# A change to a kernel

A Trainium2 kernel in raw Bass. Each change is traced through the code before it is run; then its result is given, and at the end why.

## The inputs

The reference program's inputs, by name, type and shape:

~~~text
L0_attn_hidden_states: float32 [4, 1024, 256]
L0_attn_Wq: float32 [256, 256]
L0_attn_Wk: float32 [256, 128]
L0_attn_Wv: float32 [256, 128]
L0_attn_Wo: float32 [256, 256]
L0_ffn_w1: float32 [1024, 256]
L0_ffn_b1: float32 [1024]
L0_ffn_w2: float32 [256, 1024]
L0_ffn_b2: float32 [256]
~~~

## The kernel

This version passes the check below. Parts that the changes do not touch are left out, as marked.

~~~python
from contextlib import ExitStack
import concourse.bass as bass
from concourse import mybir
F32 = mybir.dt.float32
F32R = mybir.dt.float32r
BF16 = mybir.dt.bfloat16
I32 = mybir.dt.int32
ALU = mybir.AluOpType
ACT = mybir.ActivationFunctionType
AX_X = mybir.AxisListType.X
RMAX = bass.bass_isa.ReduceOp.max
P = 128
# ... lines 13 to 20 left out
def kernel_program(nc, x, Wq, Wk, Wv, Wo, w1, b1, w2, b2, out):
    B, S, D = x.shape
    F = w1.shape[0]
    T = S // P
    NC = S // CH
    KD = D // P
    FT = F // P
    H, HD = 16, D // 16
    KVH = Wk.shape[1] // HD
    REP = H // KVH
    QT = H * HD // P
    HT = P // HD
    NQ = 4
    NPART = 6
    QPART = [0, 1, 2, 0, 1, 0]
    KPART = [0, 0, 0, 1, 1, 2]
# ... lines 37 to 41 left out
    STEPS = [(c, g, kb) for c in range(NC) for g in range(H // NQ) for kb in range(TC * (c + 1))]
    NSTEP = len(STEPS)
    NG = NC * H // NQ
# ... lines 45 to 50 left out
    def has_local(i):
        c, _, kb = STEPS[i]
        return TC * c <= kb + 1 < TC * (c + 1)
    def spans(i):
        c, _, kb = STEPS[i]
# ... lines 56 to 59 left out
    with ExitStack() as ctx:
        def sb(name, shape, dt=F32):
            return ctx.enter_context(nc.sbuf_tensor(name, shape, dt))
        def named(names, group):
            for n in names.split():
                group.append(ctx.enter_context(nc.semaphore(n)))
            return group[-len(names.split()):]
        ident = sb("ident", [P, P])
        ones = sb("ones", [P, P])
        before = sb("before", [P, P], BF16)
        after = sb("after", [P, P], BF16)
# ... lines 71 to 74 left out
        wqkv_lo = sb("wqkv_lo", [P, KD, NW], F32R)
# ... lines 76 to 79 left out
        thr = sb("thr", [P, 2, 2])
        bound = sb("bound", [P, 8])
# ... lines 82 to 129 left out
        def set_up():
            with ExitStack() as own:
                def tile(name, shape, dt=F32):
                    return own.enter_context(nc.sbuf_tensor("s_" + name, shape, dt))
                w1_nat = tile("w1_nat", [P, T, D])
                w2_nat = tile("w2_nat", [P, KD, F])
                w_tmp = tile("w_tmp", [P, 2, T * D])
# ... lines 137 to 142 left out
                def w_columns():
                    for lo, heads in ((0, NQ), (P, NQ), (D, NQ // REP)):
                        for at in range(lo, lo + P, heads * HD):
                            src, parts = w_nat[:, :, at:at + heads * HD], [w[:, :, at:at + heads * HD] for w in (wqkv_hi, wqkv_lo)]
                            yield src.rearrange("p k (h d) -> p k h d", d=HD), [w.rearrange("p k (d h) -> p k h d", d=HD) for w in parts]
                    yield w_nat[:, :, D + P:NW], [w[:, :, D + P:NW] for w in (wqkv_hi, wqkv_lo)]
                with nc.Block(no_gpsimd_drain=True) as block:
                    @block.sync
                    def _(sp):
                        sp.dma_start(w1_nat[:, :, :], w1.rearrange("(t p) d -> p t d", p=P)).then_inc(w1_in, 16)
                        sp.dma_start(w2_nat[:, :, :], w2.rearrange("(t p) f -> p t f", p=P)).then_inc(w2_in, 16)
# ... lines 154 to 158 left out
                    def _(act):
# ... lines 160 to 164 left out
                        for n, (nat, s) in enumerate(((w1_nat, w1_in), (w2_nat, w2_in))):
                            act.wait_ge(s, 16)
                            flat = nat[:, :, :].rearrange("p a n -> p (a n)")
                            act.activation(w_tmp[:, n, :], flat, ACT.Abs, accum_out=wsum[:, n:n + 1]).then_inc(wabs_done, 1)
                        act.wait_ge(wqkv_in, 48)
# ... lines 170 to 175 stand in the diff
                                dst = w1T[:, n // 2, (n % 2) * CH:(n % 2 + 1) * CH]
# ... lines 177 to 184 stand in the diff
                        lk = link(pool, set_pool, [0])
                        for t, v in ((ident, 0.0), (ones, 1.0), (before, 1.0), (after, 1.0), (head_block, 1.0), (band, 1.0)):
                            last = pool.memset(t[tuple(slice(None) for _ in t.shape)], v)
# ... lines 188 to 194 left out
                        hb = head_block[:, :].rearrange("p (g d) -> p g d", d=HD)
                        select(hb, [[-HD, HT], [0, HD]], ALU.is_ge, 0, 1, 0.0)
                        select(hb, [[HD, HT], [0, HD]], ALU.is_ge, HD - 1, -1, 0.0)
                        select(band[:, 0, :], [[-1, P]], ALU.is_ge, HOPS - P, 1, 0.0)
                        select(band[:, 1, :], [[-1, P]], ALU.is_ge, HOPS, 1, 0.0)
                        select(band[:, 1, :], [[1, P]], ALU.is_ge, HOPS, -1, 0.0)
                        select(band[:, 2, :], [[1, P]], ALU.is_ge, HOPS - P, -1, 0.0)
# ... lines 202 to 204 left out
                            for r in range(REP):
                                last = pool.tensor_copy(wk_rep[:, k, :].rearrange("p (j r d) -> p j r d", j=KVH, r=REP)[:, :, r, :],
                                                        w_nat[:, k, D:D + P].rearrange("p (j d) -> p j d", j=KVH))
# ... lines 208 to 219 stand in the diff
                        dve.wait_ge(x_in, 16)
                        for k in range(0, T, 2):
                            layer_norm(dve, lk, k)
                        dve.wait_ge(wtotal_done, 1)
# ... lines 224 to 240 stand in the diff
                        dve.wait_ge(bound_ps_done, 2)
                        lk(dve.tensor_reduce(bound_row[:, 0:1], aux_ps[0:2, 0, P:2 * P], AX_X, ALU.max))
                        dve.tensor_scalar(bound_diag[:, :], ident[0:2, 0:2], bound_row[:, 0:1], None, ALU.mult).then_inc(bound_sum_done, 1)
                        for _ in pieces:
                            pass
                        dve.wait_ge(bound_ps_done, 3)
                        dve.tensor_reduce(bound[:, 4:5], aux_ps[:, 0, 2 * P:2 * P + 2], AX_X, ALU.max).then_inc(bound_max_done, 1)
                        dve.wait_ge(bound_root_done, 1)
                        lk(dve.tensor_scalar(bound[:, 6:7], bound[:, 5:6], 1.001 * D / HD ** 0.5, None, ALU.mult))
                        lk(dve.tensor_scalar(bound[:, 7:8], bound[:, 6:7], BOUND_MAX, None, ALU.is_le))
                        lk(dve.tensor_scalar(exact_flag[:, :], bound[:, 7:8], -1.0, 1.0, ALU.mult, ALU.add))
                        lk(dve.tensor_scalar(bound[:, 6:7], bound[:, 6:7], BOUND_MAX, -1.0, ALU.min, ALU.mult))
                        lk(dve.tensor_tensor(shift[:, :], bound[:, 6:7], bound[:, 7:8], ALU.mult))
                    @block.tensor
                    def _(pe):
# ... lines 256 to 265 left out
                        def bound_chain():
                            pe.wait_ge(gram_sum_done, 1)
                            pe.matmul(aux_ps[:, 0, 8:10], head_block[:, :], bound[:, 6:8], start=True, stop=True).then_inc(bound_ps_done, 1)
                            pe.wait_ge(bound_sum_done, 1)
                            pe.transpose(aux_ps[0:2, 0, P:2 * P], bound[:, 0:2], ident[:, :]).then_inc(bound_ps_done, 1)
                            pe.wait_ge(bound_sum_done, 2)
                            pe.matmul(aux_ps[:, 0, 2 * P:2 * P + 2], ones[0:2, :], bound_diag[:, :], start=True, stop=True).then_inc(bound_ps_done, 1)
                        for n in range(2 * KD * FT // TC):
                            if n == 4:
                                bound_chain()
                            if n in (0, 4):
                                pe.wait_ge(w2_sign_done if n else w1_sign_done, 1)
                            if n == 6:
                                pe.wait_ge(bound_max_done, 1)
                            dst = sc_ps[:, n, :] if n < 4 else (att_ps[:, n - 4, :] if n < 6 else aux_ps[:, n - 6, :])
                            for q in range(TC):
                                if n < 4:
                                    src = w1_nat[:, (n % 2) * TC + q, (n // 2) * P:(n // 2 + 1) * P]
                                else:
                                    f = 2 * (n - 4) + q // 2
                                    src = w2_nat[:, q % 2, f * P:(f + 1) * P]
                                last = pe.transpose(dst[:, q * P:(q + 1) * P], src, ident[:, :])
                            last.then_inc(wT_done, 1)
        def general_path():
            sems = []
            (dve_chain, pool_chain, aux_done, aux_free0, aux_free1, aux_first, x_in, xn_done, xT_done, dots_done,
# ... lines 292 to 294 left out
             pads_done) = named(
# ... lines 296 to 299 left out
                "g_max_row_done g_max_split g_max_in g_pads_done", sems)
            aux_free, stack_in = (aux_free0, aux_free1), (stack_in0, stack_in1)
            def clear_semaphores():
                with nc.Block(no_gpsimd_drain=True) as block:
                    @block.sync
                    def _(sp):
                        lo = min(s.num for s in sems)
                        assert [s.num for s in sems] == list(range(lo, lo + len(sems)))
                        sp.sem_clear(range(lo, lo + len(sems)))
            with ExitStack() as own:
# ... lines 310 to 314 left out
                k_parts = tile("k_parts", [P, 3, S], BF16)
# ... lines 316 to 339 left out
                count = tile("count", [P, T, 4])
# ... lines 341 to 344 left out
                with nc.Block(no_gpsimd_drain=True) as block:
                    @block.gpsimd
                    def _(pool):
# ... lines 348 to 355 left out
                        pool.memset(k_stack[KROWS:KROWS + 32, :, :], 1.0).then_inc(pads_done, 1)
                    @block.vector
                    def _(dve):
                        dve.wait_ge(pads_done, 1)
                    @block.tensor
                    def _(pe):
                        pe.wait_ge(pads_done, 1)
                    @block.scalar
                    def _(act):
                        act.wait_ge(pads_done, 1)
                    @block.sync
                    def _(sp):
                        sp.wait_ge(pads_done, 1)
                clear_semaphores()
                def row_maxima():
                    flat = [probs[:, i].rearrange("p a n -> p (a n)") for i in range(3)]
# ... lines 372 to 376 left out
                    with nc.Block(no_gpsimd_drain=True) as block:
                        @block.sync
                        def _(sp):
# ... lines 380 to 383 left out
                            sp.wait_ge(stack_in[1], 16 * NPART * H // NQ)
# ... lines 385 to 481 left out
                def turn(b, main, prep, prev, x_next):
# ... lines 483 to 504 left out
                    with nc.Block(no_gpsimd_drain=True) as block:
                        @block.sync
                        def _(sp):
# ... lines 508 to 528 left out
                            def spread_rden(n):
                                sp.wait_ge(rden_done, n + 1)
                                for m in norms[n][1]:
                                    for s in range(TC):
                                        src = rden[m * HT * TC + s:(m + 1) * HT * TC:TC, :]
# ... lines 534 to 588 left out
                        def _(pe):
# ... lines 590 to 650 left out
                            def scores(i, u):
                                c, g, kb = STEPS[i]
# ... lines 653 to 661 left out
                                if near > lo:
                                    first = 0 if has_tri(i) else kb + 1
# ... lines 664 to 668 left out
                            def values(i):
                                c, g, kb = STEPS[i]
# ... lines 671 to 698 left out
                        def _(act):
# ... lines 700 to 736 left out
                            def exps(i):
                                c, g, kb = STEPS[i]
# ... lines 739 to 760 left out
                            if main:
                                tail = jobs_at(NSTEP - 0.5, 999)
                                first = [j for j in tail if j[1] == "ffn_up"]
# ... lines 764 to 788 left out
                        def _(dve):
# ... lines 790 to 798 left out
                            def job(n, kind, *a):
                                bank, before_it = bank_of[n]
                                ps = aux_ps[:, bank, :]
                                if kind == "ffn_up":
# ... lines 803 to 808 left out
                                    else:
                                        lk(ins)
                                        dve.tensor_tensor(h_lo[:, f, :], whole, h_hi[:, f, :].bitcast(F32), ALU.subtract).then_inc(hid_split, 1)
                                elif kind == "ffn_down" and a[1]:
                                    t = a[0]
                                    dve.wait_ge(aux_done, n + 1)
                                    if prev or t >= TC:
                                        dve.wait_ge(y_done, t + 1 - (0 if prev else TC))
# ... lines 817 to 827 left out
                                elif kind == "transpose":
# ... lines 829 to 834 left out
                                    dve.tensor_tensor(xT_lo[:, k, c * CH:(c + 1) * CH], ps,
                                                      xT_hi[:, k, c * CH:(c + 1) * CH].bitcast(F32), ALU.subtract).then_inc(xT_done, 1)
                                    dve.wait_ge(xT_done, m + 1)
                                    dve.sem_inc(aux_free[bank], 1)
                                elif kind in ("k_proj", "q_proj"):
                                    first = KD * NC + (a[0] if kind == "k_proj" else NC + a[1] * QT + a[0])
# ... lines 841 to 843 left out
                                    dve.wait_ge(aux_first, first + 1)
# ... lines 845 to 862 left out
                            def normalise_x(t):
                                for k in (t, t + 1):
                                    dve.tensor_scalar(xn[:, k, :], xn[:, k, :], mv[:, k, 0:1], rstd[:, k:k + 1], ALU.subtract, ALU.mult).then_inc(xn_done, 1)
# ... lines 866 to 971 left out
                    turn(b, True, True, True, x[b + 1])
                turn(B - 1, True, False, True, None)
        def fast_path():
            sems = []
# ... lines 976 to 990 stand in the diff
                    def _(sp):
                        lo = min(s.num for s in sems)
                        assert [s.num for s in sems] == list(range(lo, lo + len(sems)))
                        sp.sem_clear(range(lo, lo + len(sems)))
            with ExitStack() as own:
# ... lines 996 to 1000 left out
                k_parts = tile("k_parts", [P, 3, S], BF16)
# ... lines 1002 to 1023 left out
                count = tile("count", [P, T, 4])
# ... lines 1025 to 1033 left out
                GROUPS = H // NQ
                NPROB, BEHIND = 4, 3
                SLOT = [0, 1, 2, 0, 1, 2, 0, 1]
                FREED_BY = {3: 0, 4: 1, 5: 2, 6: 3, 7: 4, NG: 6, NG + 1: 7, NG + 2: 5}
# ... lines 1038 to 1040 left out
                def jobs_of(main, prep, prev):
# ... lines 1042 to 1052 left out
                    if prep:
# ... lines 1054 to 1058 left out
                        jobs += [(s + 5 + c, "k_proj", c) for c in range(NC)]
# ... lines 1060 to 1070 left out
                def turn(b, main, prep, prev, x_next):
                    jobs = jobs_of(main, prep, prev)
                    n_prev = TC if prev else 0
                    norms = [(0, (0, 1))] * prev + [(NG // 2, (0, 1))]
                    if not prep:
                        norms += [(NG - H // NQ // 2, (0,)), (NG, (1,))]
                    spread_by = [16 * TC * sum(len(ms) for _, ms in norms[:n + 1]) for n in range(len(norms))]
                    own = int(prev)
                    S1 = C1 if main else -7
                    last_step = 23
                    def jobs_at(lo, hi):
                        return [(n,) + j[1:] for n, j in enumerate(jobs) if lo <= j[0] < hi]
                    bank_of, used = [], [0, 0]
                    for j in jobs:
                        if j[1] == "ffn_down" and j[3]:
                            bank_of.append(bank_of[-1])
                            continue
                        bank = sum(used) % 2
# ... lines 1089 to 1094 stand in the diff
                        part = [(k_parts[:, r, c * CH:(c + 1) * CH] if kind == "k_proj" else
                                 q_parts[:, a[0], r, c * CH:(c + 1) * CH]) for r in range(3)]
                        return j, (att_raw if j % 2 else resid)[:, :], part
                    with nc.Block(no_gpsimd_drain=True) as block:
                        @block.sync
# ... lines 1100 to 1108 stand in the diff
                                    sp.dma_start(q_stack[i * HD:(i + 1) * HD, SLOT[n % NG], :, :],
# ... lines 1110 to 1122 stand in the diff
                                    sp.wait_ge(sc_done, 2 * NSTEP)
                                sp.dma_start(k_stack[KROWS:KROWS + T, :, :], far.unsqueeze(1).to_broadcast([T, KVH, S])).then_inc(kstack_in, 16)
                            def att_group(n):
                                c, g = n // (H // NQ), n % (H // NQ)
                                sp.wait_ge(att_out, n + 1)
                                if g == 0 and (c == 1 or prev):
                                    sp.wait_ge(aux_done, 1 + [i for i, j in enumerate(jobs) if j[1] == "out_proj"][n_prev - 1 + c * TC])
                                h = g * NQ
                                for q in range(NQ):
                                    row = (h % HT + q) * HD
                                    sp.dma_start(attT[row:row + HD, h // HT, :], att_raw[32 * q:32 * q + HD, :]).then_inc(att_in, 16)
                                sp.dma_start(den[h * TC:(h + NQ) * TC, :], att_raw[HD:P:32, :]).then_inc(att_in, 16)
                            def spread_rden(n):
                                sp.wait_ge(rden_done, n + 1)
                                for m in norms[n][1]:
                                    for s in range(TC):
                                        src = rden[m * HT * TC + s:(m + 1) * HT * TC:TC, :]
                                        sp.dma_start(rden_bc[:, m, s * P:(s + 1) * P],
                                                     src.unsqueeze(1).to_broadcast([HT, HD, P])).then_inc(rden_in, 16)
                            if main:
                                xb = x[b].rearrange("(t p) d -> p t d", p=P)
                                ob = out[b].rearrange("(t p) d -> p t d", p=P)
                                if prev:
                                    xp = x[b - 1].rearrange("(t p) d -> p t d", p=P)
                                    op = out[b - 1].rearrange("(t p) d -> p t d", p=P)
                                    spread_rden(0)
# ... lines 1149 to 1155 stand in the diff
                                    sp.wait_ge(y_done, TC)
                                    sp.dma_start(op[:, TC:T, :], x_prev[:, :, :]).then_inc(y_out, 16)
                                att_group(1)
                                fill_q(5)
                                att_group(2)
                                fill_q(6)
                                att_group(3)
                                spread_rden(own)
                                fill_q(7)
                                x_end = TC if prep else T
                                if prep:
                                    fill_k(0)
                                    sp.wait_ge(aux_done, n_transposes[-1] + 1)
                                    sp.wait_ge(dots_done, T)
                                sp.dma_start(xn[:, 0:x_end, :], xb[:, 0:x_end, :]).then_inc(xres_in, 16)
                                att_group(4)
                                if prep:
                                    fill_q(NG + 2)
                                    fill_k(1)
                                sp.wait_ge(y_done, n_prev + TC)
                                sp.dma_start(ob[:, 0:TC, :], xn[:, 0:TC, :]).then_inc(y_out, 16)
                                att_group(5)
                                if prep:
                                    fill_q(NG)
                                    fill_k(2)
# ... lines 1181 to 1183 left out
                                if prep:
                                    fill_k(3)
                                    fill_q(NG + 1)
                                    fill_far()
                                att_group(7)
                                if prep:
                                    sp.wait_ge(att_in, 16 * (NQ + 1) * NG)
                                else:
                                    spread_rden(own + 2)
                                    for t in range(TC, T, 2):
                                        sp.wait_ge(y_done, n_prev + t + 2)
# ... lines 1195 to 1211 stand in the diff
                                bank, before_it = bank_of[n]
                                ps = aux_ps[:, bank, :]
                                if before_it and not (kind == "ffn_down" and a[1]):
# ... lines 1215 to 1243 left out
                                elif kind in ("k_proj", "q_proj"):
                                    m, c = a if kind == "q_proj" else (QT, a[0])
                                    pe.wait_ge(xT_done, KD * NC)
# ... lines 1247 to 1257 left out
                                elif kind == "mean_row":
                                    if main:
                                        pe.wait_ge(xsum_done, 1)
# ... lines 1261 to 1273 left out
                                elif kind == "far_rows":
                                    pe.wait_ge(landmark_done, 1)
                                    last = pe.transpose(ps[0:T, 0:P], landmark[:, :], ident[:, :])
                                last.then_inc(aux_done, 1)
# ... lines 1278 to 1285 stand in the diff
                                for hh in range(2):
                                    h = g * NQ + 2 * u + hh
                                    last = pe.matmul(sc_ps[:, 2 * u + hh, lo:CH], k_stack[0:KROWS + T, h // REP, kb * P:(kb + 1) * P],
                                                     q_stack[0:KROWS + T, SLOT[n], 2 * u + hh, lo:CH], start=True, stop=True)
                                last.then_inc(sc_done, 1)
                            def values(i):
                                c, g, kb = STEPS[i]
                                n = c * (H // NQ) + g
                                if kb == 0 and n >= 2:
                                    pe.wait_ge(att_out, n - 1)
                                pe.wait_ge(exp_done, 2 * (i + 1))
                                if has_tri(i):
                                    pe.wait_ge(tri_done, TRIS[i])
                                if has_local(i):
                                    pe.wait_ge(local_done, LOCALS[i])
                                lo = spans(i)[0]
                                for q in range(NQ):
                                    j = (g * NQ + q) // REP
                                    last = pe.matmul(att_ps[32 * q:32 * q + 32, n % 2, lo:CH], v_sb[:, kb, j * VW:j * VW + 32],
                                                     probs[:, i % NPROB, q, lo:CH], start=(kb == 0), stop=(kb == TC * (c + 1) - 1))
# ... lines 1306 to 1324 left out
                        def _(act):
                            def job(n, kind, *a):
                                bank, before_it = bank_of[n]
                                ps = aux_ps[:, bank, :]
                                if kind == "ffn_up":
# ... lines 1330 to 1335 left out
                                    if u == 0 and prev:
                                        act.wait_ge(y_out, 16)
# ... lines 1338 to 1345 left out
                                elif kind in ("k_proj", "q_proj"):
                                    dst = k_parts[:, 0, a[0] * CH:(a[0] + 1) * CH] if kind == "k_proj" else \
                                        q_parts[:, a[0], 0, a[1] * CH:(a[1] + 1) * CH]
# ... lines 1349 to 1355 stand in the diff
                                    if not main:
                                        act.wait_ge(pads_done, 1)
                                    for q in range(TC):
                                        t = a[0] * TC + q
                                        last = act.activation(v_sb[:, t, 0:KVH * VW].rearrange("p (j w) -> p j w", w=VW)[:, :, 0:HD],
                                                              ps[:, q * P:(q + 1) * P].rearrange("p (j d) -> p j d", d=HD), ACT.Copy)
# ... lines 1362 to 1370 left out
                            def exps(i):
                                c, g, kb = STEPS[i]
# ... lines 1373 to 1375 left out
                                for u in range(2):
                                    act.wait_ge(sc_done, 2 * i + u + 1)
                                    us = slice(2 * u, 2 * u + 2)
                                    act.activation(probs[:, i % NPROB, us, lo:CH], sc_ps[:, us, lo:CH], ACT.Exp,
                                                   bias=shift[:, 0:1], scale=HD ** -0.5).then_inc(exp_done, 1)
# ... lines 1381 to 1389 left out
                            if main:
                                tail = jobs_at(NSTEP - 0.5, 999)
                                first = [j for j in tail if j[1] == "ffn_up"]
# ... lines 1393 to 1400 left out
                        def _(pool):
                            def residual(t, u):
                                if u == 0 and prev:
                                    pool.wait_ge(xprev_in, 16)
                                if u == n_prev:
                                    pool.wait_ge(xres_in, 16)
                                pool.wait_ge(prod_done, u + 1)
                                x_tile = x_prev[:, t - TC, :] if u < n_prev else xn[:, t, :]
                                pool.tensor_tensor(x_tile, x_tile, gate[:, t % TC, :], ALU.add).then_inc(y_done, 1)
                            def split_rest(f, u):
                                pool.wait_ge(hi_done, u // 2 + 1 if main else u + 1)
                                pool.tensor_tensor(h_lo[:, f, :], hid[:, u % NHID, :], h_hi[:, f, :].bitcast(F32),
                                                   ALU.subtract).then_inc(hid_split_pool, 1)
                            def split_third(kind, *a):
                                j, rest, part = first_parts(kind, *a)
                                pool.wait_ge(kq_cast, j + 1)
                                pool.tensor_tensor(part[2], rest, part[1], ALU.subtract).then_inc(k_split if kind == "k_proj" else q_split, 1)
                            def causal(i):
                                c, _, kb = STEPS[i]
                                block_probs = probs[:, i % NPROB, :, (kb - TC * c) * P:(kb - TC * c + 1) * P]
                                pool.wait_ge(exp_done, 2 * (i + 1))
                                pool.affine_select(out=block_probs, in_=block_probs, compare_op=ALU.is_ge, fill=0.0, base=0,
                                                   pattern=[[0, NQ], [1, P]], channel_multiplier=-1).then_inc(tri_done, 1)
                            def local(i):
                                c, _, kb = STEPS[i]
                                block_probs = probs[:, i % NPROB, :, (kb + 1 - TC * c) * P:(kb + 2 - TC * c) * P]
                                pool.wait_ge(exp_done, 2 * (i + 1))
                                pool.tensor_tensor(block_probs, block_probs, near[:, kb, :].unsqueeze(1).to_broadcast([P, NQ, P]),
                                                   ALU.mult).then_inc(local_done, 1)
# ... lines 1430 to 1436 left out
                            if not main:
# ... lines 1438 to 1443 left out
                                pool.memset(v_sb[:, :, 0:KVH * VW].rearrange("p t (j w) -> p t j w", w=VW)[:, :, :, HD:VW], 1.0).then_inc(pads_done, 1)
# ... lines 1445 to 1455 left out
                        def _(dve):
# ... lines 1457 to 1461 left out
                            def local(i):
                                c, _, kb = STEPS[i]
                                block_probs = probs[:, i % NPROB, :, (kb + 1 - TC * c) * P:(kb + 2 - TC * c) * P]
                                dve.wait_ge(exp_done, 2 * (i + 1))
                                dve.tensor_tensor(block_probs, block_probs, near[:, kb, :].unsqueeze(1).to_broadcast([P, NQ, P]),
                                                  ALU.mult).then_inc(local_done, 1)
                            def job(n, kind, *a):
                                bank, before_it = bank_of[n]
                                ps = aux_ps[:, bank, :]
                                if kind == "ffn_up" and main:
# ... lines 1472 to 1477 left out
                                    else:
                                        lk(ins)
                                        dve.tensor_tensor(h_lo[:, f, :], whole, h_hi[:, f, :].bitcast(F32), ALU.subtract).then_inc(hid_split, 1)
                                elif kind == "ffn_down" and a[1]:
                                    t = a[0]
                                    dve.wait_ge(aux_done, n + 1)
                                    if prev or t >= TC:
                                        dve.wait_ge(y_done, t + 1 - (0 if prev else TC))
# ... lines 1486 to 1496 left out
                                elif kind == "transpose":
# ... lines 1498 to 1503 left out
                                    dve.tensor_tensor(xT_lo[:, k, c * CH:(c + 1) * CH], ps,
                                                      xT_hi[:, k, c * CH:(c + 1) * CH].bitcast(F32), ALU.subtract).then_inc(xT_done, 1)
                                    dve.wait_ge(xT_done, m + 1)
                                    dve.sem_inc(aux_free[bank], 1)
                                elif kind in ("k_proj", "q_proj") and not main:
                                    j, rest, part = first_parts(kind, *a)
                                    dve.wait_ge(aux_first, KD * NC + j + 1)
                                    if j >= 2:
                                        dve.wait_ge(k_split if j < NC + 2 else q_split, j - 1 if j < NC + 2 else j - 1 - NC)
                                    dve.tensor_tensor(rest, ps, part[0], ALU.subtract).then_inc(aux_free[bank], 1)
                                    dve.wait_ge(aux_free[bank], before_it + 1)
                                    dve.tensor_copy(part[1], rest).then_inc(kq_cast, 1)
                                elif kind in ("k_proj", "q_proj"):
                                    first = KD * NC + (a[0] if kind == "k_proj" else NC + a[1] * QT + a[0])
# ... lines 1518 to 1520 left out
                                    dve.wait_ge(aux_first, first + 1)
# ... lines 1522 to 1529 left out
                                    else:
                                        ins.then_inc(k_split, 1)
                                        dve.wait_ge(k_split, c + 1)
# ... lines 1533 to 1536 left out
                                elif kind == "dilate":
                                    dve.wait_ge(aux_done, n + 1)
                                    dve.tensor_scalar(landmark[:, :], ps[:, 0:T], 1.0, None, ALU.min).then_inc(landmark_done, 1)
# ... lines 1540 to 1614 left out
                            for i in range(last_step + 1 if not main else NSTEP + BEHIND):
# ... lines 1616 to 1619 left out
                                if main:
# ... lines 1621 to 1637 left out
                                    if prep and i == ROOT_AT:
                                        pieces = inverse_deviation(dve, lk)
# ... lines 1640 to 1647 left out
                                if prep:
# ... lines 1649 to 1651 left out
                                    if i == dots_at + T // 2:
                                        pieces = token_scores()
# ... lines 1654 to 1698 left out
~~~

## The check

Each version is built for the chip and then run in the instruction-level simulator with its race detector on. The run must end, and the outputs must be finite and agree with the reference within bounds. A version can fail by a data race, a semaphore race, a deadlock, NaN or inf, wrong values, a read of memory that it has not written, or a refusal by the build. The simulator fills memory that was never written with NaN and refuses most reads of bytes that still belong to an earlier tile.

## Change 1, to the kernel above

~~~diff
--- before.py
+++ after.py
@@ -170,6 +170,9 @@
                         for src, (hi, _) in w_columns():
                             act.activation(hi, src, ACT.Copy).then_inc(w_first, 1)
                         for n in range(2 * KD * FT // TC):
+                            if n == 4:
+                                act.wait_ge(bound_max_done, 1)
+                                act.activation(bound[:, 5:6], bound[:, 4:5], ACT.Sqrt).then_inc(bound_root_done, 1)
                             act.wait_ge(wT_done, n + 1)
                             src = sc_ps[:, n, :] if n < 4 else (att_ps[:, n - 4, :] if n < 6 else aux_ps[:, n - 6, :])
                             if n < 4:
@@ -177,8 +180,6 @@
                             else:
                                 dst = w2T[:, 2 * (n - 4):2 * (n - 3), :].rearrange("p t d -> p (t d)")
                             act.activation(dst, src, ACT.Copy)
-                        act.wait_ge(bound_max_done, 1)
-                        act.activation(bound[:, 5:6], bound[:, 4:5], ACT.Sqrt).then_inc(bound_root_done, 1)
                         act.wait_ge(wo_in, 16)
                     @block.gpsimd
                     def _(pool):
@@ -208,12 +209,8 @@
                         last.then_inc(wnat_split, 1)
                         pool.wait_ge(w_first, len(list(w_columns())))
                         for src, (hi, low) in w_columns():
-                            pool.tensor_tensor(low, src, hi.bitcast(F32), ALU.subtract)
-                        pool.wait_ge(thr_done, 1)
-                        flat = w2_nat[:, :, :].rearrange("p a n -> p (a n)")
-                        lk(pool.tensor_scalar(w_tmp[:, 1, :], flat, thr[:, 1, 1:2], None, ALU.is_le))
-                        lk(pool.tensor_scalar(flat, flat, thr[:, 1, 0:1], None, ALU.is_ge))
-                        pool.tensor_tensor(flat, flat, w_tmp[:, 1, :], ALU.subtract).then_inc(w2_sign_done, 1)
+                            last = pool.tensor_tensor(low, src, hi.bitcast(F32), ALU.subtract)
+                        lk(last)
                     @block.vector
                     def _(dve):
                         lk = link(dve, set_dve, [0])
@@ -224,17 +221,19 @@
                         lk(dve.tensor_scalar(thr[:, :, 0], aux_ps[:, 0, 0:2], 1.0 / (F * D), 0.7, ALU.mult, ALU.mult))
                         dve.tensor_scalar(thr[:, :, 1], thr[:, :, 0], -1.0, None, ALU.mult).then_inc(thr_done, 1)
                         dve.wait_ge(thr_done, 1)
-                        flat = w1_nat[:, :, :].rearrange("p a n -> p (a n)")
-                        lk(dve.tensor_scalar(w_tmp[:, 0, :], flat, thr[:, 0, 1:2], None, ALU.is_le))
-                        dve.scalar_tensor_tensor(flat, flat, thr[:, 0, 0:1], w_tmp[:, 0, :], ALU.is_ge, ALU.subtract).then_inc(w1_sign_done, 1)
+                        def signs(n, nat, signed):
+                            flat = nat[:, :, :].rearrange("p a n -> p (a n)")
+                            lk(dve.tensor_scalar(w_tmp[:, n, :], flat, thr[:, n, 1:2], None, ALU.is_le))
+                            dve.scalar_tensor_tensor(flat, flat, thr[:, n, 0:1], w_tmp[:, n, :], ALU.is_ge, ALU.subtract).then_inc(signed, 1)
+                        signs(0, w1_nat, w1_sign_done)
                         dve.wait_ge(gram_done, 1)
                         lk(dve.tensor_copy(gram[:, :], aux_ps[:, 1, 0:D]))
                         lk(dve.tensor_tensor(gram[:, :], gram[:, :], aux_ps[:, 1, D:2 * D], ALU.mult))
                         for m in range(QT):
                             lk(dve.tensor_tensor(gram[:, m * P:(m + 1) * P], gram[:, m * P:(m + 1) * P], head_block[:, :], ALU.mult))
                         dve.tensor_reduce(bound[:, 6:8], gram[:, :].rearrange("p (m n) -> p m n", n=P), AX_X, ALU.add).then_inc(gram_sum_done, 1)
+                        signs(1, w2_nat, w2_sign_done)
                         pieces = inverse_deviation(dve, lk)
-                        next(pieces, None)
                         dve.wait_ge(bound_ps_done, 1)
                         dve.tensor_copy(bound[:, 0:2], aux_ps[:, 0, 8:10]).then_inc(bound_sum_done, 1)
                         next(pieces, None)
@@ -976,15 +975,15 @@
             (dve_chain, pool_chain, aux_done, aux_free0, aux_free1, aux_first, x_in, xn_done, xT_done, dots_done,
              score_done, row_done, lm_done, stack_in0, stack_in1, kstack_in, q_split, sc_done, exp_done, pv_done, att_out,
              att_in, rden_done, rden_in, attT_done, hid_split, hi_done, hid_split_pool, z_done, gate_done, prod_done,
-             y_done, xres_in, y_out, xprev_in, pads_done, kq_cast, xsum_done, q_in0, q_in1, q_in2, k_split, landmark_done,
-             far_done, tri_done, local_done) = named(
+             y_done, xres_in, y_out, xprev_in, pads_done, k_late1, k_late2, k_late3, kq_cast, xsum_done, q_in0, q_in1,
+             q_in2, k_split, landmark_done, far_done, tri_done, local_done) = named(
                 "f_dve_chain f_pool_chain f_aux_done f_aux_free0 f_aux_free1 f_aux_first f_x_in f_xn_done f_xT_done f_dots_done "
                 "f_score_done f_row_done f_lm_done f_stack_in0 f_stack_in1 f_kstack_in f_q_split f_sc_done f_exp_done f_pv_done "
                 "f_att_out f_att_in f_rden_done f_rden_in f_attT_done f_hid_split f_hi_done f_hid_split_pool f_z_done "
-                "f_gate_done f_prod_done f_y_done f_xres_in f_y_out f_xprev_in f_pads_done f_kq_cast f_xsum_done f_q_in0 "
-                "f_q_in1 f_q_in2 f_k_split f_landmark_done f_far_done f_tri_done f_local_done", sems)
+                "f_gate_done f_prod_done f_y_done f_xres_in f_y_out f_xprev_in f_pads_done f_k_late1 f_k_late2 f_k_late3 "
+                "f_kq_cast f_xsum_done f_q_in0 f_q_in1 f_q_in2 f_k_split f_landmark_done f_far_done f_tri_done f_local_done", sems)
             aux_free, stack_in = (aux_free0, aux_free1), (stack_in0, stack_in1)
-            q_in = (q_in0, q_in1, q_in2)
+            q_in, k_late = (q_in0, q_in1, q_in2), (k_late1, k_late2, k_late3)
             def clear_semaphores():
                 with nc.Block(no_gpsimd_drain=True) as block:
                     @block.sync
@@ -1089,6 +1088,9 @@
                         bank_of.append((bank, used[bank]))
                         used[bank] += 1
                     n_transposes = [n for n, j in enumerate(jobs) if j[1] == "transpose"]
+                    late_k = main and not prev
+                    def fills(slot, n):
+                        return SLOT[(3 if prev else 1) if main else NG:n].count(slot)
                     def first_parts(kind, *a):
                         c = a[-1]
                         j = c if kind == "k_proj" else NC + QT * c + a[0]
@@ -1100,9 +1102,9 @@
                         def _(sp):
                             def fill_q(n):
                                 c, g = n % NG // GROUPS, n % GROUPS
-                                if main:
+                                if n in FREED_BY and main:
                                     sp.wait_ge(sc_done, 2 * (GROUP_END[FREED_BY[n]] + 1))
-                                if n >= NG or not main:
+                                if n >= NG:
                                     sp.wait_ge(q_split, QT * c + g // QT + 1)
                                 cs = slice(c * CH, (c + 1) * CH)
                                 for i in range(NPART):
@@ -1110,13 +1112,15 @@
                                                  q_parts[half_rows(g), g // QT, QPART[i], cs]).then_inc(q_in[SLOT[n % NG]], 16)
                                 sp.dma_start(q_stack[KROWS:KROWS + T, SLOT[n % NG], :, :],
                                              later_tile[:, cs].unsqueeze(1).to_broadcast([T, NQ, CH])).then_inc(q_in[SLOT[n % NG]], 16)
-                            def fill_k(g):
-                                sp.wait_ge(k_split, NC)
-                                if main:
+                            def fill_k(g, first=False):
+                                if not first:
+                                    sp.wait_ge(k_split, NC)
+                                if main and not first:
                                     sp.wait_ge(sc_done, 2 * (GROUP_END[GROUPS + g] + 1))
+                                landed = k_late[g - 1] if first else kstack_in
                                 for i in range(NPART):
                                     sp.dma_start(k_stack[i * HD:(i + 1) * HD, 2 * g:2 * g + 2, :],
-                                                 k_parts[g * 2 * HD:(g + 1) * 2 * HD, KPART[i], :]).then_inc(kstack_in, 16)
+                                                 k_parts[g * 2 * HD:(g + 1) * 2 * HD, KPART[i], :]).then_inc(landed, 16)
                             def fill_far():
                                 sp.wait_ge(far_done, 1)
                                 if main:
@@ -1149,7 +1153,13 @@
                                     sp.dma_start(x_prev[:, :, :], xp[:, TC:T, :]).then_inc(xprev_in, 16)
                                 if prep:
                                     sp.dma_start(xn[:, :, :], x_next.rearrange("(t p) d -> p t d", p=P)).then_inc(x_in, 16)
+                                if not prev:
+                                    for g in range(1, 3):
+                                        fill_q(g)
+                                        fill_k(g, True)
                                 fill_q(3)
+                                if not prev:
+                                    fill_k(3, True)
                                 att_group(0)
                                 fill_q(4)
                                 if prev:
@@ -1195,17 +1205,17 @@
                                         sp.dma_start(ob[:, t:t + 2, :], xn[:, t:t + 2, :]).then_inc(y_out, 16)
                                 sp.wait_ge(y_out, 16 * (prev + 1 + (0 if prep else TC // 2)))
                             else:
-                                for g in range(GROUPS):
-                                    fill_k(g)
+                                fill_k(0)
                                 sp.wait_ge(pads_done, 1)
-                                for n in range(3):
-                                    fill_q(NG + n)
+                                fill_q(NG)
                                 fill_far()
                             if prep:
                                 sp.wait_ge(hid_split_pool, FT)
                                 for slot in range(3):
-                                    sp.wait_ge(q_in[slot], 16 * (NPART + 1) * (1 + main * SLOT[3:].count(slot)))
-                                sp.wait_ge(kstack_in, 16 * (NPART * GROUPS + 1))
+                                    sp.wait_ge(q_in[slot], 16 * (NPART + 1) * ((main or slot == 0) + fills(slot, NG)))
+                                sp.wait_ge(kstack_in, 16 * (NPART * (GROUPS if main else 1) + 1))
+                                for s in k_late if late_k else ():
+                                    sp.wait_ge(s, 16 * NPART)
                         @block.tensor
                         def _(pe):
                             def job(n, kind, *a):
@@ -1278,8 +1288,10 @@
                             def scores(i, u):
                                 c, g, kb = STEPS[i]
                                 n = c * GROUPS + g
-                                if kb == 0 and u == 0 and n >= 3:
-                                    pe.wait_ge(q_in[SLOT[n]], 16 * (NPART + 1) * SLOT[3:n + 1].count(SLOT[n]))
+                                if kb == 0 and u == 0 and fills(SLOT[n], n + 1):
+                                    pe.wait_ge(q_in[SLOT[n]], 16 * (NPART + 1) * fills(SLOT[n], n + 1))
+                                if kb == 0 and u == 0 and late_k and 0 < n < GROUPS:
+                                    pe.wait_ge(k_late[n - 1], 16 * NPART)
                                 lo, _ = spans(i)
                                 if i >= 1:
                                     pe.wait_ge(exp_done, 2 * (i - 1) + u + 1)
@@ -1349,7 +1361,10 @@
                                     act.wait_ge(aux_done, n + 1)
                                     if main and kind == "q_proj":
                                         for slot in range(3):
-                                            act.wait_ge(q_in[slot], 16 * (NPART + 1) * SLOT[3:GROUPS * (a[1] + 1)].count(slot))
+                                            act.wait_ge(q_in[slot], 16 * (NPART + 1) * fills(slot, GROUPS * (a[1] + 1)))
+                                    if main and kind == "k_proj" and late_k:
+                                        for s in k_late:
+                                            act.wait_ge(s, 16 * NPART)
                                     act.activation(dst, ps, ACT.Copy).then_inc(aux_first, 1)
                                 elif kind == "v_proj":
                                     act.wait_ge(aux_done, n + 1)
~~~

### Trace

1. Hunks in order.
- ACT `set_up`: the Sqrt on `bound[:, 5:6]` moves from after the `wT_done` loop to before trip n = 4.
- Pool `set_up`: the w2 sign block and its `thr_done` wait go; `lk(last)` closes the `wqkv_lo` subtractions.
- DVE `set_up`: `signs(n, nat, signed)` serves both weights, w2 after `gram_sum_done`; one `next(pieces, None)` goes.
- Fast path: semaphores `k_late1..3`; `late_k` and `fills`.
- `fill_q` and `fill_k`: changed waits; `fill_k(g, True)` counts on `k_late[g - 1]`.
- SP main turn: q fills 1, 2 and k fills 1..3 when not `prev`. SP first turn: only `fill_k(0)` and `fill_q(NG)`. End counts change.
- PE `scores` and ACT `q_proj`/`k_proj`: new waits.

2. Does the moved Sqrt make a cycle? ACT at n = 4 has evacuated trips 0..3, needing `wT_done` 4. PE reaches 4 without any wait on ACT in the printed loop, since `sc_ps[:, n, :]` has one place per n < 4. PE then runs `bound_chain()`, which needs `gram_sum_done` 1 and `bound_sum_done` 1 and 2, all from DVE. DVE gives `gram_sum_done`, runs `signs(1, ...)`, waits `bound_ps_done` 1, gives `bound_sum_done` 1, waits 2, gives 2, waits 3, then gives `bound_max_done`. None of these needs ACT trip 4. DVE next waits `bound_root_done`, which ACT gives right after `bound_max_done`. No cycle. PE's wait for `w2_sign_done` at n = 4 stands after the chain and DVE gave it before the chain's replies.

3. Data of the Sqrt: `bound[:, 4:5]` is written by the `tensor_reduce` carrying `bound_max_done`, and ACT waits on it. Column 5 is read by DVE after `bound_root_done`. Neither operand is in PSUM, so no bank is involved. Trips 6 and 7 write `aux_ps` only after PE's own `bound_max_done` wait. Ordered.

4. w2 signs on DVE. Who wrote `w2_nat`, and is ACT done reading it? ACT waits `w2_in` 16, reads it in Abs, and increments `wabs_done`; DVE's thresholds come after `wtotal_done`, which depends on the totals of both sums. `thr[:, 1, :]` is DVE's own, with `dve.wait_ge(thr_done, 1)`. `w_tmp[:, 1, :]` was last written by the same Abs. Within `signs`, `lk` orders the `is_le` before its reader, and the second instruction is the form w1 already used, with both SBUF inputs on partition 0 onward. The values are (w ≥ t) − (w ≤ −t), equal to the removed Pool code.

5. What else did the removed Pool block carry? Its last increment, `w2_sign_done`, also showed that the `wqkv_lo` subtractions were over, and the Block has `no_gpsimd_drain=True`. Now `lk(last)` makes Pool increment and wait on `set_pool` after the last subtraction. The Trainium skill's GPSIMD page says that an instruction completes only when all eight cores are done, and each core takes instructions in turn, so the last completion covers the earlier ones. `last` is bound on every path, as `w_columns()` yields several. The lost `thr_done` wait served only the moved code.

6. The removed `next(pieces, None)`: the generator is drained by `for _ in pieces` later, so nothing is lost; the body is left out, but it receives only `dve` and `lk`.

7. Names: the tuple and the string both gain three names between `pads_done` and `kq_cast`, in the same order. All are in `sems`, allotted in sequence, so the contiguity assert holds and each clear covers them.

8. Slot counts. NG = 8, GROUPS = 4, SLOT = [0,1,2,0,1,2,0,1].
First turn: `fills` slices from 8, giving 0. End waits: slot 0 → 112, matching `fill_q(8)`; slots 1, 2 → 0. `kstack_in` 16·(6+1) matches `fill_k(0)` plus `fill_far`.
Second turn (main, not prev), start 1: PE n = 0 skips; n = 1 waits `q_in[1]` 112; n = 3 waits `q_in[0]` 112; n = 7 waits `q_in[1]` 336. Fills: slot 0 gets 3, 6, 8; slot 1 gets 1, 4, 7, 9; slot 2 gets 2, 5, 10. End waits ask 3, 4, 3 times 112. Agree. `kstack_in` asks 25 DMAs: 24 of `fill_k(0..3)` and one far.
Later turns, start 3: the old numbers.

9. Can two fills in flight meet one wait? Fill 4 into slot 1 waits `sc_done` of group 1's end, and PE passed `q_in[1]` ≥ 112 before those scores. So the first seven DMAs had landed. Slot 2 with fill 5 goes the same way. Each `k_late` has six DMAs, and every waiter asks for the full 96.

10. What do the early fills read? `fill_q(1)` and `fill_q(2)` have no wait in the main turn, as 1 and 2 are not in `FREED_BY` and are below NG. Their `q_parts` come from the first turn: m = 0 and m = 1 of chunk 0, finished by Pool at `q_split` 1 and 2. SP now waits only 1 there. Is 2 seen before the block ends? DVE at j = 5 waits `q_split` ≥ j−1−NC = 2, so DVE reaches the end of that Block after it. `k_parts` is covered by SP's `k_split` ≥ NC in `fill_k(0)`. Parts 0 and 1 precede part 2 through `aux_first` and `kq_cast`. Closed.

11. `k_stack` columns 2g, 2g+1 for g = 1..3 are now unwritten until the second turn. First reader: scores of group g; h // REP with REP = 2 gives 2g + u. PE waits `k_late[n - 1]` ≥ 96 for n = 1, 2, 3 at kb = 0, u = 0, and u = 1 follows in PE order. Group 0's columns, and the far rows for all heads, landed in the first turn behind the end wait. Groups 4..7 reuse the same columns later. Slots 1 and 2 of `q_stack`, with their `later_tile` rows, are filled wholly by `fill_q` before use.

12. Overwrites. The next batch's `k_proj` writes `k_parts`; ACT waits all `k_late` at 96 first, and DVE follows ACT's `aux_first`. `q_proj` c = 0 waits one fill per slot (1, 2, 3 read chunk 0); c = 1 waits 2, 3, 2, all of 1..7. The later `fill_k(1)` waits group 5's scores, after PE's `k_late[0]` wait.

13. Can ACT's `k_late` wait hang? `fill_k(3, True)` comes right after `fill_q(3)`, which waits only for group 0's scores (step 3). Groups 1 and 2 need DMAs issued earlier. A `k_proj` placed before step 3 would block the exponentials; its start s is left out, but it follows loading, normalising and transposing the next x, and `S1` is `C1` in main. Group 3's scores need no fill later on SP. No hang in the printed lines.

14. Weighing. No fault was met. The riskiest new access is the score matmul on `k_stack` of groups 1..3, filled in the turn that reads it; `pe.wait_ge(k_late[n - 1], 16 * NPART)` closes it, and ACT's matching wait guards the source. What stays open are the unseen job steps. The forecast is a pass.

Verdict before the run: it passes the check (chance of passing: 87 in 100).

### Result

The version passed the check.

## Why change 1 passed

A near version failed with a data race:

~~~text
RaceCondition: Single-core race (core 0)
READ(wqkv_lo) without proper synchronization with prior op WRITE(wqkv_lo) which is Pool instruction #29, but this READ is only synchronized with Pool instructions through #24.
Prior Instruction I-138 :  PL TensorTensor out=[dt.float32r@wqkv_lo_set+256:[[1024, 128], [512, 2], [1, 2], [2, 16]]] in=[dt.float32@s_w_nat_set+256:[[1024, 128], [512, 2], [1, 32]], dt.float32@wqkv_hi_set+256:[[1024, 128], [512, 2], [1, 2], [2, 16]]] op=AluOpType.subtract 
[cut]
~~~

From that version to this one (the hunks that bear on the fault; 4 others are left out):

~~~diff
--- before.py
+++ after.py
@@ -210,5 +210,6 @@
                         pool.wait_ge(w_first, len(list(w_columns())))
                         for src, (hi, low) in w_columns():
-                            pool.tensor_tensor(low, src, hi.bitcast(F32), ALU.subtract)
+                            last = pool.tensor_tensor(low, src, hi.bitcast(F32), ALU.subtract)
+                        lk(last)
                     @block.vector
                     def _(dve):
@@ -1117,7 +1118,8 @@
                                 if main and not first:
                                     sp.wait_ge(sc_done, 2 * (GROUP_END[GROUPS + g] + 1))
+                                landed = k_late[g - 1] if first else kstack_in
                                 for i in range(NPART):
                                     sp.dma_start(k_stack[i * HD:(i + 1) * HD, 2 * g:2 * g + 2, :],
-                                                 k_parts[g * 2 * HD:(g + 1) * 2 * HD, KPART[i], :]).then_inc(kstack_in, 16)
+                                                 k_parts[g * 2 * HD:(g + 1) * 2 * HD, KPART[i], :]).then_inc(landed, 16)
                             def fill_far():
                                 sp.wait_ge(far_done, 1)
@@ -1288,5 +1292,5 @@
                                     pe.wait_ge(q_in[SLOT[n]], 16 * (NPART + 1) * fills(SLOT[n], n + 1))
                                 if kb == 0 and u == 0 and late_k and 0 < n < GROUPS:
-                                    pe.wait_ge(kstack_in, 16 * NPART * n)
+                                    pe.wait_ge(k_late[n - 1], 16 * NPART)
                                 lo, _ = spans(i)
                                 if i >= 1:
~~~

The risk most easily missed is the order that left with Pool's w2 block. In the original kernel, the `wqkv_lo` subtractions were followed by linked Pool instructions and `w2_sign_done`, which PE awaited; the Block itself has `no_gpsimd_drain=True`. Moving that block to DVE removed this cover. `lk(last)` puts a chain link on the last subtraction (`link`'s body is left out).

The near version lacks that line. Its message says a read of `wqkv_lo` is ordered only through Pool #24, while #29 wrote it. The printed generator yields 2 + 2 + 4 + 1 = 9 pieces. The piece at column 256 is the fifth, and 24 + 5 = 29, so #24 is likely the one carrying `wnat_split`. The reading instruction is cut.

A second risk, whose failure was not run: the near version counted the late k fills on `kstack_in`, and PE waited `16 * NPART * n`. With n = 1 that is 96, while groups 1 and 2 together can give 192, so group 2's early increments could fill the count. The DMA page decides this: engines finish independently, so each in-flight slot that is waited for separately needs its own semaphore. `landed = k_late[g - 1] if first else kstack_in` provides that.

On a chip. No chip run of this version is shown, and a pass in the simulator leaves that open.

The trace in hindsight. The forecast was right. Step 5 decided it: it asked what order the removed Pool block gave and closed that with `lk(last)`, the line the near version lacks. Steps 9 and 11 closed the shared-count risk, with 96 per group. The counts in step 8 recount as stated: 112, 336, 25 DMAs, and 3, 4, 3 fills. Step 5's account of `lk`, step 4's link from `wabs_done` to `wtotal_done` and step 13's start of `k_proj` rest on left-out lines; the pass settles these in the simulator only.

To carry over. When work moves off the Pool queue, list every earlier Pool write whose completion its last increment also published, and find the line that now orders those writes before their readers, especially where the Block ends without a Pool drain.
